# A change to a kernel

A Trainium2 kernel in raw Bass. Each change is traced through the code before it is run; then its result is given, and at the end why.

## The inputs

From the reference program:

~~~python
kernel_name = 'mk_gps_d2_gnn_r16_07cff4'
~~~

The reference program's inputs, by name, type and shape:

~~~text
x: float32 [3125, 256]
src: int32 [50000]
dst: int32 [50000]
L0_gnn_weight: float32 [256, 256]
L0_gnn_attn_l: float32 [4, 64]
L0_gnn_attn_r: float32 [4, 64]
L0_mix_w_qkv: float32 [768, 256, 5]
L0_mix_bn_gamma: float32 [768]
L0_mix_bn_beta: float32 [768]
L0_mix_w_dw: float32 [768, 1, 5]
L0_mix_w_pw: float32 [768, 32, 1]
L0_mix_w_res: float32 [256, 512, 1]
L0_mix_b_res: float32 [256]
L0_ffn_W_gat: float32 [256, 16]
L0_ffn_att_src: float32 [4, 4]
L0_ffn_att_dst: float32 [4, 4]
L0_ffn_b_gat: float32 [16]
L0_ffn_ln_gamma: float32 [16]
L0_ffn_ln_beta: float32 [16]
L0_ffn_W1: float32 [4, 256, 512]
L0_ffn_b1: float32 [4, 512]
L0_ffn_W2: float32 [4, 512, 256]
L0_ffn_b2: float32 [4, 256]
L0_ffn_edge_index: int32 [2, 65536]
L1_gnn_W_w: float32 [256, 256]
L1_gnn_W_b: float32 [256]
L1_gnn_a: float32 [256]
L1_mix_Wq: float32 [256, 256]
L1_mix_bq: float32 [256]
L1_mix_Wk: float32 [256, 256]
L1_mix_bk: float32 [256]
L1_mix_Wv: float32 [256, 256]
L1_mix_bv: float32 [256]
L1_mix_Wo: float32 [256, 256]
L1_mix_bo: float32 [256]
L1_mix_W1: float32 [256, 1024]
L1_mix_b1: float32 [1024]
L1_mix_W2: float32 [1024, 256]
L1_mix_b2: float32 [256]
L1_mix_ln1_g: float32 [256]
L1_mix_ln1_b: float32 [256]
L1_mix_ln2_g: float32 [256]
L1_mix_ln2_b: float32 [256]
L1_ffn_Wr: float32 [256, 8]
L1_ffn_W1s: float32 [256, 1024]
L1_ffn_b1s: float32 [1024]
L1_ffn_W2s: float32 [1024, 256]
L1_ffn_b2s: float32 [256]
L1_ffn_W1p: float32 [8, 256, 1024]
L1_ffn_b1p: float32 [8, 1024]
L1_ffn_W2p: float32 [8, 1024, 256]
L1_ffn_b2p: float32 [8, 256]
~~~

## The kernel

This version passes the check below. Parts that the changes do not touch are left out, as marked.

~~~python
import math
import numpy as np
import concourse.bass as bass
from concourse import mybir
from contextlib import ExitStack
FP32 = mybir.dt.float32
FP16 = mybir.dt.float16
BF16 = mybir.dt.bfloat16
I32 = mybir.dt.int32
ALU = mybir.AluOpType
ACT = mybir.ActivationFunctionType
AX = mybir.AxisListType
N = 3125
P = 125
NT = N // P
D = 256
# ... lines 17 to 34 left out
    def sem(self, name):
        self.sems.append(self.nc.alloc_semaphore(name))
        return self.sems[-1]
# ... lines 38 to 59 left out
        lo = self.used
# ... lines 61 to 68 left out
        self.sem, self.all = m.sem(name), 0
# ... lines 70 to 77 left out
    for rows in (slice(0, WHOLE), slice(WHOLE, P)):
# ... lines 79 to 101 left out
    m.X = m.sb("X", [P, NT * D])
    m.ident = m.sb("ident", [128, 128])
    m.ps = [m.keep.enter_context(nc.psum_tensor(f"bank{i}", [128, 512], FP32)) for i in range(8)]
# ... lines 105 to 224 left out
class Gnn0Nodes:
    H, C = 4, 64
# ... lines 227 to 242 left out
    def store(self, sp):
        m, H = self.m, self.H
        rows = m.XN[:, :].rearrange("p (t d) -> p t d", d=D)
        near, own = (x.rearrange("(t p) c -> p t c", p=P) for x in (m.xt_dram, m.al_dram))
        for t in range(0, NT, 5):
            ts = slice(t, t + 5)
# ... lines 249 to 273 left out
    def keep(self, dve, t, unscale):
        m = self.m
        bank = m.ps[4 + t % 4]
# ... lines 277 to 280 left out
class Gnn0Edges:
    H, C, PART = 4, 64, 5
    def __init__(self, m, near):
        H, C = self.H, self.C
# ... lines 285 to 293 left out
        self.rows = [m.sem(f"g0_rows{g}") for g in range(self.parts)]
# ... lines 295 to 310 left out
    def logits(self, dve, g):
        ts = self.of(g)
# ... lines 313 to 325 left out
    def sums(self, dve, g):
        m, H, C, ts = self.m, self.H, self.C, self.of(g)
# ... lines 328 to 346 left out
class LogScale:
    def __init__(self, m):
# ... lines 349 to 352 left out
        self.var_ready, self.root, self.ratio, self.logged, self.scaled = (
            m.sem("l0_" + x) for x in ("var_ready", "root", "ratio", "logged", "scaled"))
# ... lines 355 to 383 left out
    def scale(self, dve):
# ... lines 385 to 424 left out
    def apply(self, dve):
        m = self.m
        tiles(dve, NT, 5, lambda t, j: dve.tensor_scalar(
            m.XN[:, at(t, D)], m.X[:, at(t, D)], self.mean[:, at(t, 1)], self.rstd[:, at(t, 1)],
            ALU.subtract, ALU.mult).then_inc(self.scaled, 1))
OC = 6
def mix0_start(m, placing):
# ... lines 432 to 447 left out
    with nc.Block() as block:
# ... lines 449 to 463 left out
        def _(pe):
            for t in range(NT):
                pe.wait_ge(log.scaled, t + 1)
# ... lines 467 to 527 left out
        def _(act):
# ... lines 529 to 535 left out
            def chunk(c):
                for o in range(OC):
                    act.wait_ge(made, c * OC + o + 1)
                    act.copy(m.QT[:, c * CH + o * N:c * CH + o * N + width(c)], m.ps[o][:, 0:width(c)]).then_inc(copied, 1)
# ... lines 540 to 783 left out
class Placing:
# ... lines 785 to 805 left out
        lo, hi = self.known * BC, blocks * BC
# ... lines 807 to 818 left out
    def load(self, sp, back):
        sp.wait_ge(self.sent, 16 * self.total)
        self.loaded(sp, back, self.rows())
    def add(self, dve, back):
        dve.wait_ge(self.loaded.sem, 16)
        dve.tensor_tensor(back, self.moved[:, :], back, ALU.add)
        dve.drain()
        dve.tensor_scalar(self.ed.other[:, :], back, Sort.MID, None, ALU.add).then_inc(self.added, 1)
def floor_div(dve, q, r, pos, cols):
# ... lines 828 to 834 left out
    last = dve.scalar_tensor_tensor(r, q, -float(cols), pos, ALU.mult, ALU.add)
# ... lines 836 to 867 left out
class Sort:
# ... lines 869 to 903 left out
        self.lo = [halves[:, i * 1024 + 512:(i + 1) * 1024].rearrange("p (t b) -> p t b", b=KB) for i in range(2)]
# ... lines 905 to 973 left out
    def vector_setup(self, dve):
# ... lines 975 to 987 left out
        dve.tensor_scalar(self.val2[:, :, :], twice(ed.other[:, :]), float(N - 1), -self.MID, ALU.min, ALU.add)
        if self.placing is not None:
            p = self.placing
            dve.tensor_scalar(p.val[:, :], ed.other[:, 0:p.total], float(N - 1), -self.MID, ALU.min, ALU.add).then_inc(p.valued, 1)
# ... lines 992 to 1024 left out
        before = self.H3[:, at(t, BC), :]
# ... lines 1026 to 1028 left out
    def vector_choose(self, dve, t, j):
# ... lines 1030 to 1033 left out
        done = dve.tensor_reduce(self.pos[:, at(t, BC)], self.pick[:, :, :], AX.X, ALU.add)
# ... lines 1035 to 1095 left out
    def tensor(self, pe):
# ... lines 1097 to 1115 left out
        for near, far, blocks, first in ((m.ps[6], m.ps[7], self.nm, 0), (m.ps[0], m.ps[1], 2, self.nm)):
            near, far = near[:, 0:self.cols], far[:, 0:self.cols]
            for bank in (near, far):
                pe.matmul(bank, m.zero16[:, 0:128], m.zero16[:, 0:self.cols], start=True, stop=False)
# ... lines 1120 to 1124 left out
            for bank in (near, far):
                last = pe.matmul(bank, m.zero16[:, 0:128], m.zero16[:, 0:self.cols], start=False, stop=True)
# ... lines 1127 to 1138 left out
    def tensor_same(self, pe, t, g, j):
        bank = self.m.ps[g]
# ... lines 1141 to 1143 left out
        pe.matmul(bank[:, :].rearrange("p (c e) -> p c e", c=4), self.m.ident16[:, :],
                  self.m.neg16[:, :].unsqueeze(1).broadcast_to((128, 4, 128)), start=True, stop=False)
        for c in range(4):
            e = (g * 4 + c) * 128
            one = self.oat[j % 4][:, e:e + 128]
            last = pe.matmul(bank[:, c * 128:(c + 1) * 128], one, one, start=False, stop=c == 3)
# ... lines 1150 to 1199 left out
def sort_edges(m, ed, key_in, other_in, line_in, placing):
    with Stage(m):
        s = Sort(m, ed, key_in, other_in, line_in, m.sb, m.sb(ed.tag + "_H", [128, (ed.cols + 1) * KB]), placing)
        x_loaded = Loads(m, "x_loaded")
        with m.nc.Block() as block:
            @block.sync
            def _(sp):
                placing.clear(sp)
                s.sync(sp, lambda sp: x_loaded.nodes(sp, m.X[:, :].rearrange("p (t d) -> p t d", d=D),
# ... lines 1209 to 1227 left out
def nodes_of(table, lo=0):
    return table[lo:lo + N].rearrange("(t p) -> p t", p=P)
# ... lines 1230 to 1235 left out
        self.lo = m.sb(tag + "_lo", [P, NT])
        self.hi = m.sb(tag + "_hi", [P, NT])
        self.has = m.sb(tag + "_has", [P, NT])
class SpreadLogits:
    def __init__(self, m, tag, ed, sp_, table, logits):
# ... lines 1241 to 1249 left out
        self.loads, self.rows, self.back = (Loads(m, tag + x) for x in ("_bounds_loaded", "_rows_placed", "_raw_loaded"))
# ... lines 1251 to 1256 left out
    def reload(self, sp):
        self.back(sp, self.raw, self.placed.rearrange("(p t) h -> p t h", p=128))
    def sync(self, sp):
# ... lines 1260 to 1262 left out
        self.back(sp, self.raw, self.placed.rearrange("(p t) h -> p t h", p=128))
# ... lines 1264 to 1278 left out
    def positions(self, dve):
# ... lines 1280 to 1284 left out
        dve.tensor_scalar(first[:, :], ed.key[:, 0:1], float(N - 1), None, ALU.min)
# ... lines 1286 to 1289 left out
        dve.tensor_scalar(dst[:, :], sp_.has[:, :], -float(4 * E), float(4 * E), ALU.mult, ALU.add)
# ... lines 1291 to 1300 left out
    def spread(self, dve):
        sp_ = self.sp_
        dve.wait_ge(self.back.sem, 16)
# ... lines 1304 to 1325 left out
def join_nodes(m, tag, ed, sp_, H, F, GT, last, result, r_stored, add_nodes, own_e=None, early=None, late=None, then=None):
# ... lines 1327 to 1332 left out
    with Stage(m):
# ... lines 1334 to 1350 left out
        (dg_ready, wide, a_ready, expd, wt_ready, turned, back, summed, row_ready, carried, read, node_ready, idx_ready,
# ... lines 1352 to 1354 left out
        rows = [m.sem(f"{tag}_rows{g}") for g in range(NG)]
        with nc.Block() as block:
# ... lines 1357 to 1375 left out
            def _(dve):
# ... lines 1377 to 1397 left out
                dve.tensor_reduce(row[:, HF + H:W], a[:, :, :], AX.X, ALU.max)
# ... lines 1399 to 1414 left out
                dve.drain().then_inc(back, 1)
# ... lines 1416 to 1420 left out
                for g in range(NG):
                    ts = slice(g * GT, (g + 1) * GT)
                    has = sp_.has[:, ts].unsqueeze(2).broadcast_to((P, GT, H))
                    re = ends[g]
                    dve.wait_ge(carried, (g + 1) * GT)
                    for j in range(0, GT, per_bank):
                        n = min(per_bank, GT - j)
                        bank, lo = in_bank(g * GT + j)
                        rc = m.ps[bank][:P, lo:lo + n * (W + 1)].rearrange("p (t w) -> p t w", w=W + 1)
                        use = rc[:, :, W]
                        js = slice(j, j + n)
# ... lines 1432 to 1447 left out
                    if own_e is not None:
                        dve.tensor_tensor(mx[:, :, :], mx[:, :, :], own_e[:, ts, :], ALU.max)
                        dve.drain()
                        dve.tensor_tensor(ws[:, :, :], own_e[:, ts, :], mx[:, :, :], ALU.subtract)
# ... lines 1452 to 1466 left out
                    def carried_row(j):
                        bank, lo = in_bank(g * GT + j)
                        return m.ps[bank][:P, lo:lo + HF]
                    if own_e is None:
                        add_nodes(dve, ts, lambda j: re[:, j, 0:HF], carried_row, we[:, :, :], wc[:, :, :], den[:, :, :], read)
# ... lines 1472 to 1485 left out
            def _(pe):
# ... lines 1487 to 1495 left out
                pe.wait_ge(back, 1)
# ... lines 1497 to 1502 left out
                for t in range(NT):
                    bank, lo = in_bank(t)
                    if t >= 8 * per_bank:
                        pe.wait_ge(read, t - 8 * per_bank + 1)
                    pe.matmul(m.ps[bank][:P, lo:lo + W + 1], pick[:, t, :], row[:, :], start=True, stop=True
                              ).then_inc(carried, 1)
class GatNodes(NodeProduct):
    H, F = 4, 4
    def __init__(self, m, hg, placing):
        self.placing = placing
        self.back = m.sb("gn_back", [128, COLS0])
        super().__init__(m, "gn", self.H * self.F + 2 * self.H)
        HF, H = self.H * self.F, self.H
        m.gat_src = m.dram("gat_src", [N, HF + H])
        m.gat_dst = m.dram("gat_dst", [N, H])
# ... lines 1518 to 1525 left out
    def store(self, sp):
        m = self.m
        for t in range(0, NT, 5):
            ts = slice(t, t + 5)
            sp.wait_ge(self.kept, t + 5 + 4)
            self.stored.nodes(sp, m.gat_src.rearrange("(t p) c -> p t c", p=P)[:, ts, :], self.hg[:, ts, 0:20])
            self.stored.nodes(sp, m.gat_dst.rearrange("(t p) c -> p t c", p=P)[:, ts, :], self.hg[:, ts, 20:24])
            if t == 10:
                self.placing.load(sp, self.back[:, :])
        sp.wait_ge(self.stored.sem, self.stored.all)
    def after(self, dve):
        self.placing.add(dve, self.back[:, :])
    def prepare(self, dve):
# ... lines 1539 to 1544 left out
        for i in range(2):
            for k in range(K2):
                dve.tensor_reduce(w[:, k, HF + H * i:HF + H * (i + 1)],
                                  self.prod[:, i, k, :].rearrange("p (h c) -> p h c", h=H), AX.X, ALU.add)
# ... lines 1549 to 1551 left out
def gat_edges(m, ed, ex, near, arena, next_edges, next_lists):
# ... lines 1553 to 1559 left out
    with Stage(m):
        last = m.sb("ge_last", [128, W])
# ... lines 1562 to 1567 left out
        with Stage(m):
            s = SpreadLogits(m, "gs", ed, spread, m.gat_dst, dst_logits)
            small = Arena(m.XT, K2 * N)
# ... lines 1571 to 1577 left out
            FIRST = 3
            with nc.Block() as block:
                @block.sync
                def _(sp):
                    def keep(q):
                        cs = slice(*PARTS[q])
# ... lines 1584 to 1603 left out
                def _(pool):
                    def behind(c):
# ... lines 1606 to 1608 left out
                        elif 310 <= c < 330:
                            pool.wait_ge(s1.kept1, 2 + c - 305)
                        elif 360 <= c < 444:
                            pool.wait_ge(s1.masked, 4 + math.floor((c - 353) * 1.14) - 8)
                        elif 456 <= c < 512:
                            pool.wait_ge(s1.used4, 4 + math.floor((c - 449) * 0.67) - 4)
                    def gather(t):
                        if t >= 2:
                            pool.wait_ge(rows[t % 2], 16 * BC * (t // 2))
                        for c in range(t * BC, (t + 1) * BC):
                            if t >= FIRST and c % 2 == 0:
# ... lines 1620 to 1624 left out
                    for t in range(FIRST):
# ... lines 1626 to 1628 left out
                    for t in range(FIRST, nb):
                        gather(t)
                @block.vector
                def _(dve):
# ... lines 1633 to 1678 left out
                    def beside(q):
                        def between(dve, c):
                            if c == 0:
                                scores(q)
                            elif c == 1:
                                maxima(q)
                            elif c == 2:
                                weigh(q)
                            elif c == 3:
                                sums(q, (0, 1))
                            elif c == 4:
# ... lines 1690 to 1767 left out
def top_two(dve, s, E, gt, eq, low, sel, ready=None):
# ... lines 1769 to 1776 left out
    dve.tensor_reduce(sel, gt, AX.X, ALU.add)
    dve.drain()
    dve.tensor_scalar(sel, sel, 1.5, None, ALU.is_lt)
    done = dve.drain()
    if ready is not None:
        done.then_inc(ready, 1)
class Gates0:
    H, E, C = 4, 4, 16
    def __init__(self, m):
# ... lines 1786 to 1788 left out
        self.s, self.sel, self.gate = (m.sb("gt_" + x, [P, NT, E]) for x in ("s", "sel", "gate"))
# ... lines 1790 to 1800 left out
    def vector(self, dve):
# ... lines 1802 to 1823 left out
        dve.tensor_reduce(s[:, :, :], a[:, :, :].rearrange("p t (h e) -> p t e h", h=H), AX.X, ALU.add)
# ... lines 1825 to 1829 left out
        dve.tensor_reduce(tmp[:, :], s[:, :, :], AX.X, ALU.max)
# ... lines 1831 to 1836 left out
        dve.tensor_reduce(tmp[:, :], s[:, :, :], AX.X, ALU.add)
# ... lines 1838 to 1840 left out
        dve.tensor_tensor(self.gate[:, :, :], s[:, :, :], wide, ALU.mult)
# ... lines 1842 to 1847 left out
class ExpertWeights:
    def __init__(self, m, tag, F, ring, place=None):
        FC, self.ring = F // 128, ring
        place = place or m.sb
        self.w1 = [place(f"{tag}_w1_{i}", [128, K2, F]) for i in range(ring)]
        self.w2 = [place(f"{tag}_w2_{i}", [128, FC, D]) for i in range(ring)]
# ... lines 1854 to 1857 left out
    def load(self, sp, e, w1, b1, w2, b2):
# ... lines 1859 to 1862 left out
        sp.dma_start(self.w2[i][:, :, :], w2.rearrange("(k p) d -> p k d", p=128)).then_inc(self.arrived[i], 16)
        sp.dma_start(self.b2[i][:, :], b2.partition_broadcast(P)).then_inc(self.arrived[i], 16)
class Experts0:
    E, FC = 4, 4
    def __init__(self, m, near, arena):
# ... lines 1868 to 1872 left out
        self.rows = arena.all[:P, 0:NT * (D + 4)]
# ... lines 1874 to 1876 left out
        self.back = m.sem("x0_back")
# ... lines 1878 to 1897 left out
    def reload(self, eng, e):
        by_rows(eng, self.place[e], self.y_dram[e], self.back)
    def tensor(self, pe, e):
        m, w, FC = self.m, self.w, self.FC
        pe.wait_ge(w.arrived[e], w.landed[e])
        def body(c, nt):
            for f in range(FC):
                pe.wait_ge(self.acted, c * FC + (e * (NCH + 1) * FC + f + 1))
                for k in range(K2):
                    last = pe.matmul(m.ps[f % 4][:, 0:nt * P], w.w1[e][:, k, f * 128:(f + 1) * 128],
                                     m.XT[:, bass.ds(c * CH + k * N, nt * P)], start=k == 0, stop=k == K2 - 1)
                last.then_inc(self.up, 1)
            pe.wait_ge(self.acted, c * FC + (e * (NCH + 1) * FC + FC + 4))
            for j in range(nt):
                pe.wait_ge(self.kept, c * 4 + (e * NT + j + (2 if j == 0 else 1)))
                for f in range(FC):
                    last = pe.matmul(m.ps[4 + j % 2][:P, 0:D], self.hT[:, f, j * P:(j + 1) * P], w.w2[e][:, f, :],
# ... lines 1915 to 1918 left out
        m, w, FC = self.m, self.w, self.FC
# ... lines 1920 to 1951 left out
class Routes:
    def __init__(self, m, tag, E):
        self.tag, self.E = tag, E
        self.tiles = (2 * N + E * (TS - 1)) // TS
        self.x = m.dram(tag + "_x", [self.tiles * TS, D + 1])
        self.y = m.dram(tag + "_y", [2 * N, D])
        self.zeros = m.zero16[:, :].bitcast(FP32)
        self.cleared = Loads(m, tag + "_cleared")
    def hold(self, m):
        self.slot = m.sb(self.tag + "_slot", [P, 2, NT], I32)
        self.gate = m.sb(self.tag + "_gate", [P, 2, NT])
        self.rows = m.sb(self.tag + "_rows", [128, self.tiles], I32)
    def clear(self, sp):
        x = self.x.rearrange("(p s) d -> p s d", p=128)
# ... lines 1966 to 1972 stand in the diff
        r.hold(m)
        self.w = ExpertWeights(m, "xs", FF, 1)
        self.wr = m.sb("r1_wr", [128, K2, E])
        self.gate, self.sel, self.s = (m.sb("r1_" + x, [P, NT, E]) for x in ("gate", "sel", "s"))
        self.low = m.sb("r1_low", [P, E, E])
        self.tmp = m.sb("r1_tmp", [P, NT])
        self.st = m.sb("ln3_stats", [P, NT * 6])
        self.mean, self.var, self.rstd = (m.sb("ln3_" + x, [P, NT]) for x in ("mean", "var", "rstd"))
        self.count, self.before, self.pos, self.pick = (m.sb("x1_" + x, [128, NT, E]) for x in ("count", "before", "pos", "pick"))
        self.need, self.num, self.rest, self.end = (m.sb("x1_" + x, [128, E]) for x in ("need", "num", "rest", "end"))
# ... lines 1983 to 1985 left out
        self.same = m.sb("x1_same", [128, r.tiles - self.B])
        self.sT = [m.sb(f"xs_hT{i}", [128, FC, CH]) for i in range(2)]
        OB1, OB2 = K2 * FF, K2 * FF + FC + FC * D
        self.O2 = O2 = K2 * FF + FC
        self.rw = [m.sb(f"x1_w{i}", [128, OB2 + D]) for i in range(self.B)]
# ... lines 1991 to 1997 left out
        self.xn = m.scratch[:P, :].rearrange("p (t c) -> p t c", c=D + 1)
# ... lines 1999 to 2006 left out
        self.up, self.acted, self.down, self.read = (m.sem("xs_" + x) for x in ("up", "acted", "down", "read"))
        self.rturned, self.x_ready, self.rup, self.racted, self.rdown, self.y_read, self.y_made = (
            m.sem("x1_" + x) for x in ("rturned", "x_ready", "rup", "racted", "rdown", "y_read", "y_made"))
        self.rise_loaded, self.fall_loaded = ([m.sem(f"x1_{x}{i}") for i in range(self.B)] for x in ("rise_loaded", "fall_loaded"))
        self.x_loaded, self.y_stored = ([m.sem(f"x1_{x}{i}") for i in range(2)] for x in ("x_loaded", "y_stored"))
# ... lines 2012 to 2017 stand in the diff
        with eng.Fori(0, whole) as n:
            for u in range(6):
                body(n, u, 6 * whole)
        for i in range(6 * whole, TL):
            body(0, i, TL)
# ... lines 2023 to 2028 stand in the diff
            def _(sp):
                self.sync(sp)
            @block.gpsimd
            def _(pool):
                self.gpsimd(pool)
# ... lines 2034 to 2042 left out
    def sync(self, sp):
# ... lines 2044 to 2048 left out
        sp.wait_ge(self.first_placed[0], 16 * (NT - 5))
        sp.wait_ge(self.first_placed[1], 16 * 5)
# ... lines 2051 to 2059 left out
        for g in range(NT // self.GROUP):
            ts = slice(g * self.GROUP, (g + 1) * self.GROUP)
            for i in range(2):
                by_rows(sp, self.returned(i, ts.start, self.GROUP), made[i][:, ts, :], self.back[g])
        out = m.io["out"].rearrange("(t p) d -> p t d", p=P)
        x = m.X[:, :].rearrange("p (t d) -> p t d", d=D)
        for g in range(NT // self.GROUP):
            ts = slice(g * self.GROUP, (g + 1) * self.GROUP)
            sp.wait_ge(self.free, g + 1)
            by_rows(sp, out[:, ts, :], x[:, ts, :], self.out_stored)
        sp.wait_ge(self.out_stored, 32 * (NT // self.GROUP))
    def returned(self, i, t, n):
        if i == 0:
            rows = self.m.XN[:, t * D:(t + n) * D]
        elif t < self.HERE:
            rows = self.rw[0][:P, t * D:(t + n) * D]
        else:
            rows = self.rw[1][:P, (t - self.HERE) * D:(t - self.HERE + n) * D]
        return rows.rearrange("p (t d) -> p t d", d=D)
    def gpsimd(self, pool):
        m, r, E, TL = self.m, self.r, self.E, self.r.tiles
        def rise_weights(i):
            pool.indirect_dma_start(out=self.rw[i % self.B][:, 0:self.O2], out_offset=None, in_=m.io["L1_ffn_rise"],
                                    in_offset=bass.IndirectOffsetOnAxis(ap=r.rows[:, i:i + 1], axis=0),
                                    bounds_check=128 * E - 1, oob_is_err=False).then_inc(self.rise_loaded[i % self.B], 16)
        def fall_weights(i):
            pool.indirect_dma_start(out=self.rw[i % self.B][:, self.O2:], out_offset=None, in_=m.io["L1_ffn_fall"],
                                    in_offset=bass.IndirectOffsetOnAxis(ap=r.rows[:, i:i + 1], axis=0),
                                    bounds_check=128 * E - 1, oob_is_err=False).then_inc(self.fall_loaded[i % self.B], 16)
# ... lines 2089 to 2091 left out
        pool.iota(self.xn[:, :, D], [[-P, NT]], base=2 * N, channel_multiplier=-1, allow_small_or_imprecise_dtypes=True)
# ... lines 2093 to 2097 left out
        for g in range(5):
            pool.wait_ge(self.normed, 5 * g + 5)
            x = m.X[:, 5 * g * D:5 * (g + 1) * D].rearrange("p (t d) -> p t d", d=D)
# ... lines 2101 to 2104 left out
        for i in range(self.B):
            rise_weights(i)
            fall_weights(i)
        def scatter(i, t, done):
            pool.indirect_dma_start(out=r.x, out_offset=bass.IndirectOffsetOnAxis(ap=r.slot[:, i, t:t + 1], axis=0),
                                    in_=self.xn[:, t, :], in_offset=None,
                                    bounds_check=TL * TS - 1, oob_is_err=False).then_inc(done, 16)
        late = NT - 5
# ... lines 2113 to 2121 stand in the diff
            for k in ((0, 1) if i == 0 else (i + 1,)):
                if k + self.B < TL:
                    pool.wait_ge(self.racted, (k + 1) * self.FC + 4)
                    rise_weights(k + self.B)
            pool.wait_ge(self.y_made, i + 1)
            if i + self.B < TL:
                fall_weights(i + self.B)
            pool.indirect_dma_start(out=r.y, out_offset=bass.IndirectOffsetOnAxis(ap=self.goal[i % 4][:, 0:1], axis=0),
                                    in_=self.ys[i % 2][:, 0, :], in_offset=None,
                                    bounds_check=2 * N - 1, oob_is_err=False).then_inc(self.y_stored[i % 2], 16)
    def vector(self, dve):
        m, S, TL = self.m, self.S, self.r.tiles
        self.vector_norm(dve)
        self.vector_gates(dve)
        self.vector_routes(dve)
# ... lines 2137 to 2146 stand in the diff
            dve.tensor_copy(self.xT[i % 2][:, :, :], m.ps[6][:, 0:K2 * TS].rearrange("p (k c) -> p k c", k=K2))
            dve.drain().then_inc(self.x_ready, 1)
        dve.sem_inc(self.y_read, 2)
        take(0)
        take(1)
        for i in range(TL):
            if i >= 2:
                dve.wait_ge(self.y_stored[i % 2], 16 * (i // 2))
            if i + 2 < TL:
                take(i + 2)
            dve.wait_ge(self.rdown, i + 1)
# ... lines 2158 to 2184 stand in the diff
        tiles(dve, NT, 5, lambda t, j: dve.bn_stats(self.st[:, at(t, 6)], m.X[:, at(t, D)]))
        dve.drain()
        moments(dve, s3, self.mean[:, :], self.var[:, :], self.tmp[:, :], D).then_inc(self.var_ready, 1)
        dve.wait_ge(self.std_ready, 1)
        dve.reciprocal(self.rstd[:, :], self.var[:, :])
        dve.drain()
        for t in range(NT):
            dve.tensor_scalar(self.xn[:, t, 0:D], m.X[:, t * D:(t + 1) * D], self.mean[:, t:t + 1], self.rstd[:, t:t + 1],
                              ALU.subtract, ALU.mult).then_inc(self.normed, 1)
    def vector_gates(self, dve):
# ... lines 2195 to 2199 left out
        dve.tensor_reduce(tmp[:, :], s[:, :, :], AX.X, ALU.max)
# ... lines 2201 to 2204 left out
        dve.tensor_reduce(tmp[:, :], s[:, :, :], AX.X, ALU.add)
# ... lines 2206 to 2214 left out
        dve.tensor_reduce(tmp[:, :], s[:, :, :], AX.X, ALU.add)
# ... lines 2216 to 2218 left out
        dve.tensor_tensor(self.gate[:, :, :], s[:, :, :], wide, ALU.mult)
        dve.drain()
    def vector_routes(self, dve):
        m, r, E, TL, sel = self.m, self.r, self.E, self.r.tiles, self.sel[:, :, :]
        TOP = float(1 << 15)
        count, before, pos, pick = self.count, self.before, self.pos, self.pick
        need, num, rest, end, slot, row = self.need, self.num, self.rest, self.end, self.slot, self.row
# ... lines 2226 to 2231 left out
        dve.tensor_scalar(need[:, :], before[:, NT - 1, :], float(TS - 1), None, ALU.add)
        dve.drain()
        dve.tensor_tensor(before[:, :, :], before[:, :, :], count[:, :, :], ALU.subtract)
        floor_div(dve, num[:, :], rest[:, :], need[:, :], TS)
        dve.tensor_tensor_scan(end[:, :], m.ones[:, 0:E], num[:, :], 0.0, ALU.mult, ALU.add)
        dve.drain()
        dve.tensor_tensor(rest[:, :], end[:, :], num[:, :], ALU.subtract)
# ... lines 2239 to 2241 left out
        dve.tensor_scalar(rest[:, :], rest[:, :], float(TS), None, ALU.mult)
# ... lines 2243 to 2245 left out
        dve.tensor_tensor(pos[:, :, :], pos[:, :, :], rest[:, :].unsqueeze(1).broadcast_to((128, NT, E)), ALU.add)
        dve.wait_ge(self.lined, 1)
        dve.tensor_tensor(self.same[:, :], row[:, self.B:], row[:, 0:TL - self.B], ALU.is_equal)
# ... lines 2249 to 2251 left out
        dve.scalar_tensor_tensor(row[:, self.B:], self.same[:, :], float(128 * E), row[:, self.B:], ALU.mult, ALU.add)
# ... lines 2253 to 2259 left out
        dve.tensor_reduce(slot[:, 1, :], pick[:P, :, :], AX.X, ALU.max)
        dve.drain()
        dve.tensor_reduce(slot[:, 0, :], before[:P, :, :], AX.X, ALU.max)
# ... lines 2263 to 2267 left out
        for i in range(2):
            dve.tensor_tensor(pick[:P, :, :], p, slot[:, i, :].unsqueeze(2).broadcast_to((P, NT, E)), ALU.is_equal)
            dve.drain()
            dve.tensor_tensor(pick[:P, :, :], pick[:P, :, :], self.gate[:, :, :], ALU.mult)
            dve.drain()
            dve.tensor_reduce(r.gate[:, i, :], pick[:P, :, :], AX.X, ALU.add)
            dve.drain()
    def tensor(self, pe):
        m, w, r, FC, S, E = self.m, self.w, self.r, self.FC, self.S, self.E
        def gates(t):
            pe.wait_ge(self.moved, t + 1)
            for k in range(K2):
                done = pe.matmul(m.ps[7][:P, t * E:(t + 1) * E], m.XT[:, t * P + k * N:(t + 1) * P + k * N], self.wr[:, k, :],
                                 start=k == 0, stop=k == K2 - 1)
            done.then_inc(self.made, 1)
        def up(c):
            n = self.width(c)
            for f in range(FC):
                if c * FC + f >= 4:
                    pe.wait_ge(self.acted, c * FC + f - 3)
                for k in range(K2):
                    done = pe.matmul(m.ps[f % 4][:, 0:n], w.w1[0][:, k, f * 128:(f + 1) * 128],
                                     m.XT[:, c * CH + k * N:c * CH + k * N + n], start=k == 0, stop=k == K2 - 1)
                done.then_inc(self.up, 1)
        def down(c):
# ... lines 2293 to 2302 stand in the diff
        for t in range(NT):
            pe.wait_ge(self.normed, t + 1)
            if t >= 4:
                pe.wait_ge(self.moved, t - 3)
            for k in range(K2):
                done = pe.transpose(m.ps[t % 4][:, k * P:(k + 1) * P], self.xn[:, t, k * 128:(k + 1) * 128], m.ident[:P, :P])
# ... lines 2309 to 2333 left out
        def rise(n, u):
            j, b = u % 2, u % self.B
            pe.wait_ge(self.rise_loaded[b], n * 32 + (16 * (u // self.B) + 16))
            pe.wait_ge(self.x_ready, n * 6 + (u + 1))
            for f in range(FC):
                pe.wait_ge(self.racted, n * (6 * FC) + (u * FC + f + 1))
                for k in range(K2):
                    done = pe.matmul(m.ps[f % 4][:, 0:TS], self.rw1[b][:, k, f * 128:(f + 1) * 128], self.xT[j][:, k, :],
                                     start=k == 0, stop=k == K2 - 1)
                done.then_inc(self.rup, 1)
        def fall(n, u):
            j, b = u % 2, u % self.B
            pe.wait_ge(self.fall_loaded[b], n * 32 + (16 * (u // self.B) + 16))
            pe.wait_ge(self.racted, n * (6 * FC) + (u * FC + FC + 4))
            pe.wait_ge(self.y_read, n * 6 + (u + 1))
            for f in range(FC):
                done = pe.matmul(m.ps[4 + j][:, 0:D], self.hT[j][:, f, :], self.rw2[b][:, f, :], start=f == 0, stop=f == FC - 1)
            done.then_inc(self.rdown, 1)
        turn(0, 0)
        pe.wait_ge(self.x_ready, 1)
        turn(0, 1)
        pe.wait_ge(self.read, 4 * self.FIRST)
        rise(0, 0)
        def body(n, u, end):
            if end < r.tiles or u + 1 < r.tiles:
                rise(n, u + 1)
            if end < r.tiles or u + 2 < r.tiles:
                turn(n, u + 2)
            fall(n, u)
        self.all_tiles(pe, body)
        up(5)
        up(6)
        pe.wait_ge(self.y_read, r.tiles + 2)
# ... lines 2367 to 2373 stand in the diff
            if c >= 2:
                act.wait_ge(self.down, 4 * (c - 1))
            for f in range(FC):
                act.wait_ge(self.up, c * FC + f + 1)
                act.activation(self.sT[c % 2][:, f, 0:n], m.ps[f % 4][:, 0:n], ACT.Gelu, bias=w.b1[0][:, f:f + 1]
                               ).then_inc(self.acted, 1)
# ... lines 2380 to 2387 left out
        for c in range(self.FIRST):
            hidden(c)
        def body(n, u, end):
            for f in range(FC):
                act.wait_ge(self.rup, n * (6 * FC) + (u * FC + f + 1))
                act.activation(self.hT[u % 2][:, f, :], m.ps[f % 4][:, 0:TS], ACT.Gelu, bias=self.rb1[u % self.B][:, f:f + 1]
                               ).then_inc(self.racted, 1)
        act.sem_inc(self.racted, 4)
# ... lines 2396 to 2401 stand in the diff
    FIRST = 1
    def __init__(self, m, ex, ed):
        self.m, self.ex, self.ed, self.ROW = m, ex, ed, D + 2 * self.H
        self.gates = Gates0(m)
        m.wh_dram = m.dram("wh_dram", [N, D + self.H])
        m.s_dram = m.dram("s_dram", [N, self.H])
# ... lines 2408 to 2421 left out
        self.rows = ex.rows.rearrange("p (t c) -> p t c", c=self.ROW)
# ... lines 2423 to 2429 left out
    def x(self, t):
        return self.m.X[:, t * D:(t + 1) * D]
# ... lines 2432 to 2434 left out
        lo, hi = self.GROUPS[g]
# ... lines 2436 to 2440 left out
    def sync(self, sp):
# ... lines 2442 to 2448 left out
        for i in range(2):
            half = io["L1_gnn_a"][(1 - i) * F:(2 - i) * F].partition_broadcast(128)
            for h in range(H):
                self.loads(sp, self.att[:, i, h * F:(h + 1) * F], half)
# ... lines 2453 to 2456 left out
        for lo, hi in self.GROUPS:
# ... lines 2458 to 2466 left out
        for lo, hi in self.GROUPS:
# ... lines 2468 to 2474 left out
    def prepare(self, dve):
# ... lines 2476 to 2482 left out
        for i in range(2):
            lo = D + H * i
            for k in range(K2):
                dve.tensor_reduce(w[:, k, lo:lo + H], prod[:, i, k, :].rearrange("p (h c) -> p h c", h=H),
                                  AX.X, ALU.add)
            dve.tensor_reduce(bias[:, lo:lo + H], prod[:, i, K2, :].rearrange("p (h c) -> p h c", h=H),
                              AX.X, ALU.add)
        dve.drain().then_inc(self.w_ready, 1)
    def places(self, dve):
# ... lines 2492 to 2496 left out
        dve.scalar_tensor_tensor(self.dst[:, :], self.none[:, :], float(4 * 128 * self.ed.cols), self.bound[:, 0, :],
# ... lines 2498 to 2500 left out
    def vector(self, dve):
        m, gates = self.m, self.gates
        def combine(g):
            lo, hi = self.GROUPS[g]
            if g >= self.FIRST:
                x = self.group(m.X, g)
                for i, e in enumerate((1, 2, 3, 0)):
                    dve.wait_ge(self.gated, 4 * (g - self.FIRST) + i + 1)
# ... lines 2509 to 2511 left out
            for e in (1, 2, 3, 0):
                for t in range(lo, hi):
                    dve.scalar_tensor_tensor(self.x(t), self.y(e, t), gates.gate[:, t, e:e + 1], self.x(t), ALU.mult, ALU.add)
# ... lines 2515 to 2522 left out
        def norm(g):
            ts = slice(*self.GROUPS[g])
            dve.wait_ge(self.std_ready, g + 1)
            dve.reciprocal(self.rstd[:, ts], self.var[:, ts])
            dve.drain()
            dve.scalar_tensor_tensor(self.less[:, ts], self.mean[:, ts], -1.0, self.rstd[:, ts], ALU.mult, ALU.mult
                                     ).then_inc(self.norm_ready, 1)
        def add_rows(g):
            lo, hi = self.GROUPS[g]
            x = self.group(m.X, g).rearrange("p (t d) -> p t d", d=D)
# ... lines 2533 to 2543 left out
        dve.wait_ge(self.ex.back, 32 * self.ex.E)
        last = len(self.GROUPS) - 1
# ... lines 2546 to 2558 left out
    def scalar(self, act):
# ... lines 2560 to 2563 left out
        def gate(g):
            for e in (1, 2, 3, 0):
                for t in range(*self.GROUPS[g]):
                    done = act.activation(self.y(e, t), self.y(e, t), ACT.Identity, scale=self.gates.gate[:, t, e:e + 1])
                done.then_inc(self.gated, 1)
        act.wait_ge(self.ex.back, 32 * self.ex.E)
        act.wait_ge(self.gates.ready, 1)
        gate(self.FIRST)
        for g, (lo, hi) in enumerate(self.GROUPS):
            act.wait_ge(self.var_ready, g + 1)
            act.sqrt(self.var[:, lo:hi], self.var[:, lo:hi]).then_inc(self.std_ready, 1)
            if self.FIRST < g + 2 < len(self.GROUPS):
                gate(g + 2)
            act.wait_ge(self.norm_ready, g + 1)
            for t in range(lo, hi):
                act.activation(m.XN[:, t * D:(t + 1) * D], self.x(t), ACT.Identity, bias=self.less[:, t:t + 1],
                               scale=self.rstd[:, t:t + 1]).then_inc(self.normed, 1)
# ... lines 2581 to 2584 left out
    def tensor(self, pe):
        m = self.m
        for lo, hi in self.GROUPS:
# ... lines 2588 to 2596 left out
            for t in range(lo, hi):
                pe.wait_ge(self.moved, t + 3)
                pe.wait_ge(self.kept, t + 1)
                for k in range(K2):
                    last = pe.matmul(self.row_bank(t), m.XT[:, t * P + k * N:t * P + k * N + P], self.w[:, k, :],
# ... lines 2602 to 2622 left out
def gnn1_edges_mix1(m, ed):
    H, F, cols = 2, 128, ed.cols
    W = D + 2 * H
    with Stage(m):
        spread = Spread(m, "he", ed, H)
        result = m.dram("he_result", [128 * cols, W])
        last = m.sb("he_last", [128, W])
        sums_and_mix1(m, ed, spread, result, last)
        none = m.sb("he_none", [P, NT])
        def add_nodes(dve, ts, re, rc, we, wc, den, read):
            dve.tensor_scalar(none[:, ts], spread.has[:, ts], -1.0, 1.0, ALU.mult, ALU.add)
            dve.drain()
            dve.tensor_tensor(den, den, none[:, ts].unsqueeze(2).broadcast_to((P, ts.stop - ts.start, H)), ALU.add)
# ... lines 2636 to 2641 left out
            for rows, w in ((re, we), (rc, wc)):
                for j in range(ts.stop - ts.start):
                    for h in range(H):
                        lo = (ts.start + j) * D + h * F
                        x = m.X[:, lo:lo + F]
                        done = dve.scalar_tensor_tensor(x, rows(j)[:, h * F:(h + 1) * F], w[:, j, h:h + 1], x,
                                                        ALU.mult, ALU.add)
                    if rows is rc:
                        done.then_inc(read, 1)
                dve.drain()
        join_nodes(m, "hj", ed, spread, H, F, 5, last, result, None, add_nodes)
class Mix1:
    HD = 32
    WORDS = 3720
    def __init__(self, m, hT):
# ... lines 2657 to 2659 left out
        self.w2 = m.sb("m1_w2", [128, FF // 128, D])
        self.bq, self.nbq, self.g1, self.s1 = (m.sb("m1_" + x, [128, K2]) for x in ("bq", "nbq", "g1", "s1"))
        self.b1 = m.sb("m1_b1", [128, FF // 128])
        self.rows = m.sb("m1_rows", [1, 2, D])
# ... lines 2664 to 2685 left out
    def load(self, sp):
# ... lines 2687 to 2690 left out
        for t, name in ((self.wq, "Wq"), (self.wo, "Wo"), (self.w1, "W1"), (self.w2, "W2")):
# ... lines 2692 to 2704 left out
    def keys_tensor(self, pe):
# ... lines 2706 to 2709 left out
        def keys(t):
            if t >= 2:
                pe.wait_ge(self.kx, t - 1)
            for half, w in ((0, self.wk), (1, self.wv)):
                for k in range(K2):
                    last = pe.matmul(m.ps[t % 2][:P, half * D:(half + 1) * D], m.XT[:, k * N + t * P:k * N + (t + 1) * P],
# ... lines 2716 to 2763 left out
def sums_and_mix1(m, ed, spread, result, last):
# ... lines 2765 to 2767 left out
    FC = FF // 128
# ... lines 2769 to 2773 left out
    assert nb == NT
    with Stage(m):
# ... lines 2776 to 2791 left out
        rows, stored = ([m.sem(f"he_{k}{i}") for i in range(R)] for k in ("rows", "stored"))
# ... lines 2793 to 2795 left out
        S = {k: m.sem("m2_" + k) for k in names}
        halves = lambda bank, w: bank.rearrange("p (k c) -> p k c", k=2)[:, :, 0:w]
        two = lambda bank, w, size=CW: halves(bank[:, 0:2 * size], w)
        out_of = lambda bank, j: bank[:P, j * D:(j + 1) * D]
        with nc.Block() as block:
            @block.gpsimd
            def _(pool):
                def behind(c, half, column):
                    if half and column == 4:
                        pool.wait_ge(S["std0"], c + 1)
                    elif half and column == 9:
                        pool.wait_ge(S["y_ready"], c + 1)
                    elif half and column == 13:
                        pool.wait_ge(S["q_phi"], c + 2)
                    elif not half and column == 4:
                        pool.wait_ge(S["o_ready"], c + 2)
                    elif not half and column == 8:
                        pool.wait_ge(S["acted"], c * FC + 2)
                    elif not half and column == 11:
                        pool.wait_ge(S["acted"], c * FC + 4)
                    elif not half and column == 14:
# ... lines 2817 to 2847 left out
            def _(pe):
# ... lines 2849 to 2899 left out
                def down(c):
# ... lines 2901 to 2903 left out
                    for j in range(tiles_of(c)):
# ... lines 2905 to 2909 left out
                        for f in range(FC):
                            done = pe.matmul(out, hT[:, f, j * P:(j + 1) * P], x.w2[:, f, :], start=False, stop=f == FC - 1)
# ... lines 2912 to 2928 left out
            def _(act):
                def weigh(t):
# ... lines 2931 to 2934 left out
                    for c in range(BC):
                        for h in range(H):
                            f = buf[j][:, c, h * F:(h + 1) * F]
                            done = act.activation(f, f, ACT.Copy, scale=e[j][:, c, h:h + 1])
                        done.then_inc(weighted, 1)
                def queries(c):
# ... lines 2941 to 2944 left out
                    for o in range(K2):
                        act.activation(ql[:, o, 0:w], two(m.ps[0], w)[:, o, :], ACT.Relu, bias=x.nbq[:, o:o + 1], scale=-1.0)
# ... lines 2947 to 2949 left out
                    act.activation(ql[:, :, 0:w], ql[:, :, 0:w], ACT.Exp, scale=-1.0).then_inc(S["q_phi"], 1)
# ... lines 2951 to 2956 left out
                def move(c):
                    w = width(c)
                    act.wait_ge(S["y_turned"], c + 1)
                    for k in range(K2):
                        act.activation(yT(c)[:, k, :], two(m.ps[3], w)[:, k, :], ACT.Identity, bias=x.s1[:, k:k + 1],
                                       scale=x.g1[:, k:k + 1])
# ... lines 2963 to 2997 left out
            def _(dve):
                def logits(t):
# ... lines 3000 to 3011 left out
                    for h in range(H):
                        back = mx[:, ::-1, h]
                        dve.tensor_tensor_scan(back, spread.pen[:, lo + 1:hi + 1][:, ::-1], back, -BIG, ALU.add, ALU.max)
# ... lines 3015 to 3021 left out
                def sums(t):
# ... lines 3023 to 3035 left out
                    for h in range(H):
                        f = slice(h * F, (h + 1) * F)
# ... lines 3038 to 3044 left out
                def variance(c, bank, r):
                    nt = tiles_of(c)
                    for j in range(nt):
                        dve.bn_stats(st[:, j, :], out_of(bank, j))
# ... lines 3049 to 3090 left out
                def second_norm(c):
# ... lines 3092 to 3095 left out
                    for j in range(nt):
                        xx = m.X[:, (c * CT + j) * D:(c * CT + j + 1) * D]
# ... lines 3098 to 3125 left out
def program(nc, io, stop=99):
    m = Net(nc, io)
    with m.keep:
# ... lines 3129 to 3133 left out
        m.XT = m.sb("XT", [128, K2 * N])
        routes = Routes(m, "x1", 8)
        with Stage(m):
# ... lines 3137 to 3140 left out
            if stop >= 2:
                with Stage(m):
                    m.QT = m.sb("QT", [128, OC * N])
# ... lines 3144 to 3168 left out
def pack_experts(W1, b1, W2, b2):
    E, _, F = W1.shape
# ... lines 3171 to 3173 left out
def layouts(inputs):
# ... lines 3175 to 3178 left out
    out["first_dst"] = np.ascontiguousarray(dst[:N].reshape(NT, P).T)
    out["first_src"] = np.ascontiguousarray(src[:N].reshape(NT, P).T)
# ... lines 3181 to 3195 left out
def kernel(**inputs):
# ... lines 3197 to 3200 left out
    io = {k: nc.dram_tensor("in_" + k, a.shape, mybir.dt.from_np(a.dtype), kind="ExternalInput").ap()
          for k, a in arrays.items()}
    io["out"] = nc.dram_tensor("out", (N, D), FP32, kind="ExternalOutput").ap()
# ... lines 3204 to 3206 left out
~~~

## The check

Each version is built for the chip and then run in the instruction-level simulator with its race detector on. The run must end, and the outputs must be finite and agree with the reference within bounds. A version can fail by a data race, a semaphore race, a deadlock, NaN or inf, wrong values, a read of memory that it has not written, or a refusal by the build. The simulator fills memory that was never written with NaN and refuses most reads of bytes that still belong to an earlier tile. The race detector takes semaphore waits and drains, with what follows from them, as order. Queue order serves between TensorE's matmuls and transposes, except in the row-tile case below; on another engine it does not order a compute instruction's write after an earlier compute instruction's read, whatever the distance. It also counts as data races, when nothing orders them, two engines on one PSUM bank and 32-partition quadrant, reads included; two matmuls from different row tiles of one tiling mode into one bank and quadrant; and two Pool instructions in which different Q7 cores both read or both write the same 16 partitions, the cores being counted from each operand's start partition. A wait on an engine's compute instruction covers its earlier compute instructions. Most reads of SBUF or PSUM bytes last written under another tensor's name are refused, padding included.

## Change 1, to the kernel above

~~~diff
--- before.py
+++ after.py
@@ -1966,7 +1966,7 @@
         self.cleared(sp, x, self.zeros.unsqueeze(1).broadcast_to((128, self.tiles * TS // 128, D + 1)))
 class Ffn1:
     E, FC, S = 8, FF // 128, TS // 128
-    FIRST, GROUP, HERE, B = 5, 5, 15, 3
+    FIRST, GROUP, HERE, B, SCALED = 5, 5, 15, 3, 2
     def __init__(self, m, r):
         self.m, self.r = m, r
         E, FC, S = self.E, self.FC, self.S
@@ -2012,6 +2012,7 @@
         self.first_placed = [m.sem(f"x1_first_placed{i}") for i in range(2)]
         self.back = [m.sem(f"x1_back{g}") for g in range(NT // self.GROUP)]
         self.free, self.out_stored = m.sem("x1_free"), m.sem("out_stored")
+        self.recoded, self.scaled = m.sem("x1_recoded"), m.sem("x1_scaled")
     def all_tiles(self, eng, body):
         TL = self.r.tiles
         whole = (TL - 2) // 6
@@ -2023,6 +2024,9 @@
     @staticmethod
     def width(c):
         return P * (4 if c < NCH else 1)
+    def shared_out(self, t):
+        half = t // 2 % 2
+        return self.m.ps[4 + t % 2][:P, half * D:(half + 1) * D]
     def run(self):
         with self.m.nc.Block() as block:
             @block.sync
@@ -2113,9 +2117,7 @@
         for t in range(NT):
             scatter(0, t, self.first_placed[t // late])
         for k, ts in enumerate((slice(0, late), slice(late, NT))):
-            pool.wait_ge(self.first_placed[k], 16 * (ts.stop - ts.start))
-            pool.tensor_scalar(self.xn[:, ts, D], self.xn[:, ts, D], -float(N), None, ALU.add)
-            pool.drain()
+            pool.wait_ge(self.recoded, k + 1)
             for t in range(ts.start, ts.stop):
                 scatter(1, t, self.placed)
         for i in range(TL):
@@ -2137,10 +2139,17 @@
         def add_shared(t):
             x = m.X[:, t * D:(t + 1) * D]
             dve.wait_ge(self.down, t + 1)
-            dve.tensor_tensor(x, m.ps[4 + t % 2][:P, 0:D], x, ALU.add).then_inc(self.read, 1)
+            dve.tensor_tensor(x, self.shared_out(t), x, ALU.add).then_inc(self.read, 1)
+        def recode(k, ts):
+            dve.wait_ge(self.first_placed[k], 16 * (ts.stop - ts.start))
+            dve.tensor_scalar(self.xn[:, ts, D], self.xn[:, ts, D], -float(N), None, ALU.add).then_inc(self.recoded, 1)
         dve.wait_ge(self.biased, 5)
         for t in range(4 * self.FIRST):
             add_shared(t)
+            if t == 7:
+                recode(0, slice(0, NT - 5))
+            elif t == 9:
+                recode(1, slice(NT - 5, NT))
         def take(i):
             dve.wait_ge(self.rturned, i + 1)
             dve.tensor_scalar(self.goal[i % 4][:, :], self.xs[i % 2][:, :, D], -1.0, float(2 * N), ALU.mult, ALU.add)
@@ -2158,27 +2167,29 @@
             dve.tensor_tensor(self.ys[i % 2][:, 0, :], m.ps[4 + i % 2][:, 0:D], self.rb2[i % self.B], ALU.add
                               ).then_inc(self.y_read, 1)
             dve.drain().then_inc(self.y_made, 1)
-        rest = list(range(4 * self.FIRST, NT))
-        for g in range(NT // self.GROUP):
-            if g + 1 == NT // self.GROUP:
-                for t in rest:
-                    add_shared(t)
-                dve.drain()
-            self.add_routed(dve, g)
-            if g > 0:
-                for t in rest[0:2]:
-                    add_shared(t)
-                rest = rest[2:]
+        assert NT - 4 * self.FIRST == self.GROUP
+        last = NT // self.GROUP - 1
+        for g in range(last):
+            self.add_routed(dve, g).then_inc(self.free, 1)
+        self.add_routed(dve, last)
+        for t in range(4 * self.FIRST, NT):
+            add_shared(t)
+        dve.drain().then_inc(self.free, 1)
     def add_routed(self, dve, g):
         lo = g * self.GROUP
         rows = [self.returned(i, lo, self.GROUP) for i in range(2)]
         dve.wait_ge(self.back[g], 64)
         for i in range(2):
-            for j in range(self.GROUP):
-                x = self.m.X[:, (lo + j) * D:(lo + j + 1) * D]
-                dve.scalar_tensor_tensor(x, rows[i][:, j, :], self.r.gate[:, i, lo + j:lo + j + 1], x, ALU.mult, ALU.add)
+            if i == 0 and g >= self.SCALED:
+                dve.wait_ge(self.scaled, g - self.SCALED + 1)
+                x = self.m.X[:, lo * D:(lo + self.GROUP) * D].rearrange("p (t d) -> p t d", d=D)
+                dve.tensor_tensor(x, rows[i], x, ALU.add)
+            else:
+                for j in range(self.GROUP):
+                    x = self.m.X[:, (lo + j) * D:(lo + j + 1) * D]
+                    dve.scalar_tensor_tensor(x, rows[i][:, j, :], self.r.gate[:, i, lo + j:lo + j + 1], x, ALU.mult, ALU.add)
             done = dve.drain()
-        done.then_inc(self.free, 1)
+        return done
     def vector_norm(self, dve):
         m = self.m
         s3 = self.st[:, :].rearrange("p (t s) -> p t s", s=6)
@@ -2293,10 +2304,10 @@
             pe.wait_ge(self.acted, (c + 1) * FC)
             for j in range(4 if c < NCH else 1):
                 t = 4 * c + j
-                if t >= 2:
-                    pe.wait_ge(self.read, t - 1)
+                if t >= 4:
+                    pe.wait_ge(self.read, t - 3)
                 for f in range(FC):
-                    done = pe.matmul(m.ps[4 + t % 2][:P, 0:D], self.sT[c % 2][:, f, j * P:(j + 1) * P], w.w2[0][:, f, :],
+                    done = pe.matmul(self.shared_out(t), self.sT[c % 2][:, f, j * P:(j + 1) * P], w.w2[0][:, f, :],
                                      start=f == 0, stop=f == FC - 1)
                 done.then_inc(self.down, 1)
         pe.wait_ge(self.wr_loaded.sem, 16)
@@ -2367,7 +2378,7 @@
         down(5)
         down(6)
     def scalar(self, act):
-        m, w, FC, S = self.m, self.w, self.FC, self.S
+        m, w, r, FC, S = self.m, self.w, self.r, self.FC, self.S
         xt = m.XT[:, :].rearrange("p (k n) -> p k n", k=K2)
         def hidden(c):
             n = self.width(c)
@@ -2396,6 +2407,13 @@
         self.all_tiles(act, body)
         for c in range(self.FIRST, NCH + 1):
             hidden(c)
+        for g in range(self.SCALED, NT // self.GROUP):
+            rows = self.returned(0, g * self.GROUP, self.GROUP)
+            act.wait_ge(self.back[g], 64)
+            for j in range(self.GROUP):
+                t = g * self.GROUP + j
+                act.activation(rows[:, j, :], rows[:, j, :], ACT.Copy, scale=r.gate[:, 0, t:t + 1])
+            act.drain().then_inc(self.scaled, 1)
 class NodesBetween:
     H, F = 2, 128
     GROUPS = ((0, 6), (6, 12), (12, 18), (18, 23), (23, 25))
~~~

### Trace

1. The diff, hunk by hunk.
- `Ffn1` constants: adds `SCALED = 2`.
- New semaphores `recoded` and `scaled`.
- `shared_out(t)`: PSUM bank `4 + t % 2`, columns `half * D` to `(half + 1) * D`, with `half = t // 2 % 2`.
- Pool: drops the wait on `first_placed[k]`, the `tensor_scalar` on `xn[:, ts, D]` and the drain; waits on `recoded >= k + 1`.
- VectorE `add_shared` reads `shared_out(t)`; `recode` moves to VectorE, after t = 7 and t = 9.
- VectorE tail: reorders `add_routed` and `add_shared`; moves the increments of `free`.
- `add_routed`: for i = 0 and g >= 2, waits on `scaled` and adds with one `tensor_tensor`.
- TensorE `down`: waits `read >= t - 3` for t >= 4 instead of `read >= t - 1` for t >= 2; writes `shared_out(t)`.
- ScalarE: binds `r`; scales `returned(0, ...)` (in `XN`) in place by `r.gate` for g = 2, 3, 4; increments `scaled`.

2. Geometry of `shared_out`. D = 256 fp32, a bank is `[128, 512]` fp32, so two halves fill one bank exactly.
- t = 0: bank 4, columns 0 to 255. t = 1: bank 5, 0 to 255.
- t = 2: bank 4, 256 to 511. t = 3: bank 5, 256 to 511.
- t = 4: bank 4, 0 to 255. t = 12: bank 4, 0 to 255. t = 24: bank 4, 0 to 255.
All use partitions `[:P]` = 0 to 124, which touch all four quadrants. The same bytes return every four tiles, but the same bank returns every two. The slices are in bounds and each matmul output stays inside one bank.

3. Does the new wait protect the bytes? `add_shared(t)` increments `read` once per tile, in the order of t, so `read >= n` means tiles 0 to n − 1 have been read. For t = 4 TensorE waits `read >= 1`: tile 0, with the same bytes, is done. For t = 24 it waits `read >= 21`: tile 20 is done. Byte reuse is ordered.

4. Does the new wait protect the bank? Run `down(0)`, after `pe.wait_ge(self.acted, (c + 1) * FC)`.
- t = 0: no wait; matmuls into bank 4, then `done.then_inc(self.down, 1)` gives `down` = 1.
- VectorE passes `dve.wait_ge(self.down, t + 1)` for t = 0 and reads bank 4, columns 0 to 255.
- t = 1: TensorE writes bank 5.
- t = 2: `if t >= 4` is false, so there is no wait. TensorE writes bank 4, columns 256 to 511.
The old line `pe.wait_ge(self.read, t - 1)` gave `read >= 1` at t = 2 and held these matmuls behind the read of tile 0. Nothing between t = 1 and t = 2 in `down` replaces it. In the other direction, `add_shared(0)` waits only for `biased >= 5` and `down >= 1`, not `down >= 3`. `biased` is waited for after the normalisation; its increments are in lines left out, and the printed Pool loop near them works on `m.X` after waits on `normed`, with no printed wait on `down`.

The Trainium skill, page "PSUM — Partial Sum Buffer", states that two engines on one bank and quadrant at once collide even at disjoint columns, and that PSUM has to be guarded by bank and quadrant, not by address. The check counts such a pair as a data race. The TensorE write of tile 2 and the VectorE read of tile 0 are both on bank 4, quadrants 0 to 3, with no order either way.

5. Does the fault persist later? At t = 3 the write to bank 5 is unordered against the read of tile 1. At t = 10 the wait is `read >= 7` (tiles 0 to 6), while tile 8 is read from bank 4. In the tail, `down(5)` at t = 22 waits `read >= 19`, met long before, while `add_shared(20)` reads bank 4; there the reads come late, after `add_routed(dve, last)`, but whether that path orders them after tile 22's write depends on ScalarE lines and is not needed. At t = 24 the wait is `read >= 21`, while tile 22 is read from the same bank. The unordered pair repeats through the loop.

6. Do the written-bits add wrong values? `start=f == 0` at t = 2 clears the bits of all of bank 4, but not the data. Tile 0's group has issued all its FC matmuls earlier, and the same skill page says matmuls complete in program order. No open group loses its bits, so this adds no fault.

7. `recode` on VectorE. It waits `first_placed[0] >= 16 * 20 = 320` and `first_placed[1] >= 16 * 5 = 80`; `scatter(0, t, self.first_placed[t // late])` with `late` = 20 gives exactly these full counts. The first scatters have therefore finished reading `xn` before the write. The `iota` that wrote `xn[:, :, D]` precedes those scatters on Pool; the lines between are left out. Pool's `wait_ge(self.recoded, k + 1)` waits on the increment attached to the `tensor_scalar`, so the second scatters read the new column. The two recodes touch disjoint tiles. Can it deadlock? The first scatters need the slots from `vector_routes`, which VectorE runs before `add_shared`; no printed Pool line before them waits on `read`. No cycle shows.

8. ScalarE scaling. It waits `back[g] >= 64`: two `by_rows` calls per group with two DMAs of 16 each, as `32 * (NT // self.GROUP)` for `out_stored` confirms. For g = 2, 3, 4 VectorE waits `scaled >= 1, 2, 3`, matching three `act.drain().then_inc(self.scaled, 1)`. `r.gate` is written in `vector_routes`, which ends in a drain; ScalarE is behind it through `rup`, `x_ready` and the drain in `take`. `ACT.Copy` with a pointer scale in SBUF has the form of the activation in `weigh`, on `[P, D]` rows with a `[P, 1]` scale. The sum `gate * rows + x` is unchanged in value up to rounding.

9. Tail order. ScalarE runs `hidden(5)` and `hidden(6)` before scaling; `hidden(6)` waits `down >= 4 * 5 = 20`, already met. `down(5)` (t = 20 to 23) needs `read >= 17` to `20`, met. `down(6)` needs `read >= 21`, given by `add_shared(20)` after `add_routed(4)`, which needs only `back` and `scaled`. No cycle. `free` gets 4 + 1 = 5 increments, the last on the drain after tiles 20 to 24, so the output store of group 4 follows them. `add_routed` ends in a drain before `add_shared(20)` touches the same `X` columns. The assert gives 25 − 20 = 5 = `GROUP`.

10. Weighing. The recode, the scaling and the tail order close on their waits, and no deadlock or value fault was found. The bank sharing in step 4 leaves the matmuls of tile 2 unordered against `add_shared(0)` on bank 4, from the first `down` call on and independent of timing, since the detector goes by semaphores and drains. The forecast is a data race by PSUM bank conflict between TensorE and VectorE.

Verdict before the run: it fails with a data race (chance of passing: 3 in 100).

### Result

The version failed with a data race.

~~~text
PsumBankConflict: PSUM bank conflict (core 0): DVE READ(bank4) and the earlier PE WRITE(bank4) both use PSUM bank 4, partitions 0-31, and nothing orders them: the earlier instruction is PE instruction #9211 and engine DVE is only synchronized with PE instructions through #9195.
Prior Instruction I-23004 :  PE Matmult out=[dt.float32@bank4_set+256:[[512, 125], [1, 256]]] in=[dt.float32@xs_w2_0_set+1792:[[2048, 128], [1, 256]], dt.float32@xs_hT0_set+3750:[[4000, 128], [1, 125]]] start_tensor_calc=False stop_tensor_calc=True tile_size=(128, 128) tile_position=(0, 0)  update:S[xs_down]++1
Current Instruction I-21773 : DVE TensorTensor wait:S[xs_down]>=1 out=[dt.float32@X_set:[[6400, 125], [1, 256]]] in=[dt.float32@bank4_set:[[512, 125], [1, 256]], dt.float32@X_set:[[6400, 125], [1, 256]]] op=AluOpType.add  update:S[xs_read]++1
~~~

## Trying a fix

Step 4 found it. The PE write `bank4+256` (#9211, `hT0+3750` = 7 × 500 + 2 × 125) is tile 2; the DVE read with `xs_down>=1` is tile 0, ordered only through #9195. Paired tiles and waits can order bank-sharing halves, and they keep four outputs deep.

~~~diff
--- before.py
+++ after.py
@@ -2026,6 +2026,6 @@
         return P * (4 if c < NCH else 1)
     def shared_out(self, t):
-        half = t // 2 % 2
-        return self.m.ps[4 + t % 2][:P, half * D:(half + 1) * D]
+        half = t % 2
+        return self.m.ps[4 + t // 2 % 2][:P, half * D:(half + 1) * D]
     def run(self):
         with self.m.nc.Block() as block:
@@ -2139,5 +2139,5 @@
         def add_shared(t):
             x = m.X[:, t * D:(t + 1) * D]
-            dve.wait_ge(self.down, t + 1)
+            dve.wait_ge(self.down, min(t // 2 * 2 + 2, NT))
             dve.tensor_tensor(x, self.shared_out(t), x, ALU.add).then_inc(self.read, 1)
         def recode(k, ts):
@@ -2306,5 +2306,5 @@
                 t = 4 * c + j
                 if t >= 4:
-                    pe.wait_ge(self.read, t - 3)
+                    pe.wait_ge(self.read, t // 2 * 2 - 2)
                 for f in range(FC):
                     done = pe.matmul(self.shared_out(t), self.sT[c % 2][:, f, j * P:(j + 1) * P], w.w2[0][:, f, :],
~~~

Each bank now holds tiles 2q and 2q + 1. VectorE reads after both writes, and TensorE refills only after both reads: tile 4 waits for `read >= 2`, tile 24 for `read >= 22`. Tiles 20 and 21 need `down >= 22`, which TensorE reaches with `read >= 20`; tile 24 caps at 25, so no cycle shows. The main risk is a fault the first hid, in the moved recode or the ScalarE scaling, whose neighbours are partly left out. Chance of passing: 85 in 100.

The patched version passed the check.

The pass confirms that pairing tiles 2q and 2q + 1 in a bank, with waits on both sides, closes the race: a cure, though not run on a chip. It keeps the four outputs and gives up overlap inside a pair: tile 0's read now waits for tile 1's matmuls. The alternative was restoring `pe.wait_ge(self.read, t - 1)` for t >= 2 and giving up the added depth. The `read >= 20` behind `down >= 22` comes from the wait before `rise(0, 0)`; tiles 20 and 21 wait for 18 in `down`. The moved recode and the scaling were not tested alone.

## Why change 1 failed

The deciding rule comes from the Trainium skill, "PSUM — Partial Sum Buffer": two engines on one bank and quadrant collide even at disjoint columns. In the kernel before the change, `if t >= 2` with `read >= t - 1` protected the bank as well as the bytes. On a chip, overlapping accesses would raise `PSUM_COLLISION` and could return wrong reads (not run).

The trace in hindsight. The forecast was right, and step 4 decided it. Step 4 leaned on left-out lines for `biased`; the message settles that nothing there orders the pair. Step 5's later pairs (t = 3, 10, 24) recount correctly, but the message does not report them; the patched version's `shared_out` puts the two tiles of each of these pairs in different banks. Step 5's open doubt on t = 22 can be narrowed from the printed ScalarE lines: `hidden(6)` waits only for `down >= 20` and for `up`, which TensorE raises before `down(5)`, so no printed wait orders the read of tile 20 after the write of tile 22. Some sync lines before `back` are left out. Steps 7 and 8 rested partly on left-out lines; the patched version keeps `recode` and the ScalarE scaling, so the check accepts them there. Step 9's tail order is kept too, but under other counts: `down(5)` now waits `read >= 18` and 20, and `down(6)` waits `read >= 22`, given by `add_shared(21)`.

To carry over. When a change packs two matmul outputs into one PSUM bank and loosens the TensorE wait to the byte-reuse distance, check that each write and each VectorE read of the same bank and quadrant are still ordered, either by a TensorE wait for the read or by a VectorE wait for the write, starting with the first trips that now have no wait.
